# A change to a kernel

A Trainium2 kernel in raw Bass. Each change is traced through the code before it is run; then its result is given, and at the end why.

## The kernel

This version passes the check below. Parts that the changes do not touch are left out, as marked.

~~~python
import concourse.bass as bass
from concourse import mybir
from contextlib import ExitStack, contextmanager
P = 128
FINE = 8
KEY_ROWS = 3
SRC_BITS = 13
MOST_EQUAL = 15.0
STEPS = 10
ALPHA = 0.1
SLOPE = 0.2
EPS = 1e-5
BIG = 1e30
ONE, SCORE, DST1, SRC1, SRC = 128, 129, 130, 131, 132
ROW = 133
FP32, FP16, BF16 = mybir.dt.float32, mybir.dt.float16, mybir.dt.bfloat16
FP8, I32, U32, U16, U8 = mybir.dt.float8e4, mybir.dt.int32, mybir.dt.uint32, mybir.dt.uint16, mybir.dt.uint8
ALU = mybir.AluOpType
ACT = mybir.ActivationFunctionType
X = mybir.AxisListType.X
# ... lines 21 to 23 left out
        self.nodes, self.edges = n_nodes, n_edges
        self.EP = max(p for p in range(1, P + 1) if n_edges % p == 0)
        self.ET = n_edges // self.EP
        self.CH = max(c for c in range(1, 26) if self.ET % (2 * c) == 0)
        self.W = -(-n_nodes // P)
        mean = n_edges * P / n_nodes
        self.CAP = int(-(-(mean + 5 * mean ** 0.5) // P))
# ... lines 31 to 38 left out
class Chain:
    def __init__(self, eng, sem):
        self.eng, self.sem, self.n = eng, sem, 0
    def add(self, ins):
        ins.then_inc(self.sem, 1)
        self.n = self.n + 1
    def wait(self):
        self.eng.wait_ge(self.sem, self.n)
    def link(self, ins):
        self.add(ins)
        self.wait()
    @contextmanager
    def loop(self, trips, per):
        start = self.n
        with self.eng.Fori(0, trips) as i:
            self.n = start + i * per
            counted = Counted(self, per)
            yield i
            counted.check()
        self.n = start + trips * per
class Counted:
    def __init__(self, chain, per):
        self.chain, self.per, self.calls = chain, per, 0
        self.add = chain.add
        chain.add = self.counting
# ... lines 64 to 69 left out
def scratch(nc, name, shape, dtype):
    return nc.dram_tensor(name, shape, dtype)
def constants(nc, sb, s):
    c = {}
    c["row"] = sb("c_row", [P, P], FP32)
# ... lines 75 to 79 left out
    c["before"] = sb("c_before", [P, P], FP32)
    c["we"] = sb("c_we", [P, P], FP32)
# ... lines 82 to 84 left out
def slots_phase(nc, s, c, k, src, dst, att_w, att_b):
    ctx = ExitStack()
    with ctx:
        def sb(name, shape, dt):
            return ctx.enter_context(nc.sbuf_tensor(name, shape, dt))
        def sem(name):
            return ctx.enter_context(nc.semaphore(name))
        EP, ET, W = s.EP, s.ET, s.W
# ... lines 93 to 99 left out
        slot = [sb("slot_d", [EP, ET], FP32), sb("slot_s", [EP, ET], FP32)]
        own = sb("own_order", [EP, ET], FP32)
# ... lines 102 to 105 left out
        first = [sb("first_d", [P, W], FP32), sb("first_s", [P, W], FP32)]
# ... lines 107 to 110 left out
        most = sb("most", [P, 8], FP32)
# ... lines 112 to 122 left out
        start8i = sb("start8i", [P, s.FG], I32)
        row8i = sb("row8i", [P, s.FG], I32)
# ... lines 125 to 128 left out
        ps_deg = ctx.enter_context(nc.psum_tensor("ps_deg", [P, 512], FP32))
        ps = [ctx.enter_context(nc.psum_tensor(f"ps_tot{i}", [P, 512], FP32)) for i in range(4)]
        loaded, consts, own_dve, hots, hist, summed, totals = (
            sem("sl_loaded"), sem("sl_consts"), sem("sl_dve"), sem("sl_hots"), sem("sl_hist"),
# ... lines 133 to 140 stand in the diff
            d = dst.rearrange("(p t) -> p t", t=ET)
            eng.dma_start(ends[0][:, 0:ET], d).then_inc(loaded, 16)
            eng.dma_start(ends[0][0:EP - 1, ET:ET + 1], d[1:EP, 0:1], allow_slow_non_contiguous=True).then_inc(loaded, 16)
            eng.dma_start(ends[1][:, 0:ET], src.rearrange("(p t) -> p t", t=ET)).then_inc(loaded, 16)
            w2 = att_w.rearrange("(a n) -> a n", a=2)
            eng.dma_start(c["wn"][:, :], w2[0:1, :].broadcast_to([P, P])).then_inc(loaded, 16)
            eng.dma_start(c["we"][:, :], w2[1:2, :].broadcast_to([P, P])).then_inc(loaded, 16)
            eng.dma_start(c["b"][:, :], att_b.rearrange("(a n) -> a n", a=1).broadcast_to([P, 1])).then_inc(loaded, 16)
            eng.wait_ge(keyed, 1)
            flat = k["keys"].rearrange("r c -> (r c)")
            eng.dma_start(flat[0:s.edges].rearrange("(p t) -> p t", t=ET), key[:, :]).then_inc(stored, 16)
            eng.dma_start(flat[s.edges:s.KR * P].rearrange("(a n) -> a n", a=1), tail[:, :]).then_inc(stored, 16)
# ... lines 153 to 170 left out
            iota(k["wcol"][:, :], [[1, W]], 0, 0)
        N_CONSTS = 13
        @block.vector
# ... lines 174 to 179 stand in the diff
            for n in range(2):
                ch.add(eng.memset(slot[n][:, :], 0.0))
            ch.add(eng.memset(onesw[:, :], 1.0))
# ... lines 183 to 185 left out
            ch.add(eng.memset(most[:, :], 0.0))
# ... lines 187 to 191 left out
            ch.add(eng.tensor_scalar(c["before"][:, :], c["row"][:, :], c["col"][:, 0:1], None, ALU.is_gt))
# ... lines 193 to 198 left out
            eng.wait_ge(loaded, 16 * 6)
# ... lines 200 to 202 left out
                ch.add(eng.tensor_scalar(k["end1"][n][:, :], ends[n][:, 0:ET], 1.0, None, ALU.add))
            ch.link(eng.tensor_scalar(tmp_i[:, :], ends[0][:, 0:ET], P - 1, None, ALU.bitwise_and))
            ch.add(eng.tensor_copy(low[:, :], tmp_i[:, :]))
            ch.add(eng.tensor_copy(k["src_i"][:, :], ends[1][:, 0:ET]))
            ch.link(eng.tensor_scalar(key[:, :], ends[0][:, 0:ET], SRC_BITS, None, ALU.logical_shift_left))
            eng.tensor_tensor(key[:, :], key[:, :], ends[1][:, 0:ET], ALU.bitwise_or).then_inc(keyed, 1)
# ... lines 209 to 215 left out
            eng.drain().then_inc(totals, 1)
            n_ch = ET // (2 * s.CH)
            with ch.loop(n_ch, 0) as i:
                for b in range(2):
                    eng.wait_ge(hist, i * 2 + b + 1)
                    cols = slice(None), bass.ds((i * 2 + b) * s.CH, s.CH)
# ... lines 222 to 227 left out
            eng.wait_ge(summed, 2)
# ... lines 229 to 247 left out
                ch.link(eng.scalar_tensor_tensor(k["slot"][n][:, :], slot[n][:, :], k["flags"][0:EP, 0:1],
                                                 own[:, :], ALU.mult, ALU.add))
# ... lines 250 to 252 left out
            eng.wait_ge(summed, 3)
# ... lines 254 to 264 left out
        def _(eng):
            eng.sem_inc(hist, 2)
# ... lines 267 to 270 left out
            eng.matmul(ps[2][:, 0:1], c["ones"][:, :], most[:, 0:1], start=True, stop=True).then_inc(summed, 2)
            n_ch = ET // (2 * s.CH)
            def chunk(b, n, first, last):
                eng.wait_ge(hots, 2 * n + 2)
                for t in range(s.CH):
                    m = eng.matmul(ps_deg[:, 0:W], hot_lo[:, b, t, :], hot_hi[:, b, t, :],
                                   start=first and t == 0, stop=last and t == s.CH - 1)
                m.then_inc(hist, 1)
            chunk(0, 0, True, False)
            chunk(1, 1, False, n_ch == 1)
            if n_ch > 1:
                if n_ch > 2:
                    with eng.Fori(1, n_ch - 1) as i:
                        chunk(0, i * 2, False, False)
                        chunk(1, i * 2 + 1, False, False)
                chunk(0, 2 * n_ch - 2, False, False)
                chunk(1, 2 * n_ch - 1, False, True)
# ... lines 288 to 293 stand in the diff
    k["base8"] = sb("k_base8", [P, s.FG], FP32)
    k["deg"] = sb("k_deg", [P, s.W], FP32)
    k["deg0"] = sb("k_deg0", [P, s.W], FP32)
    k["keyrow"] = sb("k_keyrow", [P, KEY_ROWS, s.FG], I32)
    k["most8"] = sb("k_most8", [P, 1], FP32)
    k["flags"] = sb("k_flags", [P, 4], FP32)
    k["list"] = [scratch(nc, f"edge_list_{n}", [s.W * s.WS, ROW], FP32).ap() for n in ("dst", "src")]
    k["root"] = sb("k_root", [P, s.W], FP32)
    k["keep"] = sb("k_keep", [P, s.W], FP32)
    k["unscale"] = sb("k_unscale", [P, 1], FP32)
    k["first_node"] = sb("k_first_node", [P, s.W], FP32)
    k["node_rows"] = scratch(nc, "node_rows", [s.W, 2, P], FP32).ap()
# ... lines 306 to 311 stand in the diff
    return k
def of_edges(nc, sb, s, k):
# ... lines 314 to 396 stand in the diff
        def sb(name, shape, dt):
            return ctx.enter_context(nc.sbuf_tensor(name, shape, dt))
        def sem(name):
            return ctx.enter_context(nc.semaphore(name))
        W, FG, FC, R = s.W, s.FG, s.FC, KEY_ROWS
# ... lines 402 to 404 left out
        key = sb("a_key", [P, FG, R, P], I32)
# ... lines 406 to 413 left out
        cols = sb("a_cols", [P, FC], FP16)
# ... lines 415 to 418 left out
        most = sb("a_most", [P, 4], FP32)
        allmost = sb("a_allmost", [P, 4], FP32)
        flat = lambda t: t[:, :, :, :].rearrange("p g r e -> p (g r e)")
        psum = [ctx.enter_context(nc.psum_tensor(f"a_ps{i}", [P, 512], FP32)) for i in range(RING)]
        pst = [ctx.enter_context(nc.psum_tensor(f"a_pst{i}", [P, 512], FP32)) for i in range(2)]
        gathered, consts, own_dve, ready, turn, copied = (
            sem("ad_gathered"), sem("ad_consts"), sem("ad_dve"), sem("ad_ready"), sem("ad_turn"), sem("ad_copied"))
        begun = sem("ad_begun")
        hot, built, evicted, summed, most_ready, most_all = (
# ... lines 428 to 430 left out
        block = ctx.enter_context(nc.Block())
# ... lines 432 to 439 left out
        def _(eng):
# ... lines 441 to 444 left out
            for g in range(FG):
                for r in range(R):
                    eng.indirect_dma_start(
                        key[:, g, r, :], None, k["keys"],
                        bass.IndirectOffsetOnAxis(ap=k["keyrow"][:, r, g:g + 1], axis=0)).then_inc(gathered, 16)
            eng.wait_ge(most_ready, 1)
            eng.partition_all_reduce(allmost[:, :], most[:, :], P, bass.bass_isa.ReduceOp.max).then_inc(most_all, 1)
        @block.vector
        def _(eng):
# ... lines 454 to 460 left out
            eng.tensor_copy(flat(lowf), flat(tmp)).then_inc(ready, 1)
# ... lines 462 to 467 left out
            ch.wait()
# ... lines 469 to 473 left out
            eng.tensor_tensor(flat(column), flat(column), flat(inside), ALU.add).then_inc(ready, 1)
# ... lines 475 to 488 left out
            eng.wait_ge(summed, W)
            ch.add(eng.tensor_reduce(most[:, 0:1], sums[:, :], X, ALU.max))
            eng.tensor_copy(most[:, 1:2], k["most8"][:, :]).then_inc(most_ready, 1)
            eng.wait_ge(most_all, 1)
# ... lines 493 to 499 left out
        def _(eng):
            eng.sem_inc(built, RING)
# ... lines 502 to 505 left out
            def body(j, b, visit):
                for g in range(G):
                    n = j * G + g
                    eng.wait_ge(hot, n + 1)
                    eng.wait_ge(evicted, n + 1)
                    for r in range(R):
                        m = eng.matmul(psum[g % RING][:, 0:FC], hot_low[:, g % RING, r, :], hot_col[:, g % RING, r, :],
                                       start=r == 0, stop=r == R - 1)
                    m.then_inc(built, 1)
            windows(eng, body)
        @block.scalar
        def _(eng):
            eng.sem_inc(copied, 2)
# ... lines 519 to 521 left out
            eng.sem_inc(evicted, RING)
            def body(j, b, visit):
                eng.wait_ge(stored[b], 16 * visit)
                eng.wait_ge(summed, j)
                for g in range(G):
                    n = j * G + g
                    eng.wait_ge(built, RING + n + 1)
                    eng.sem_inc(begun, 1)
# ... lines 530 to 533 left out
                eng.copy(sums[:, bass.ds(j * G, G)], part[b][:, :]).then_inc(summed, 1)
            windows(eng, body)
        @block.sync
        def _(eng):
            def body(j, b, visit):
                eng.wait_ge(evicted, RING + (j + 1) * G)
                eng.dma_start(k["adj"][bass.ds(j, 1), :, :].squeeze(0),
                              out8[b][:, :, :].rearrange("p w n -> p (w n)").bitcast(U32)).then_inc(stored[b], 16)
            windows(eng, body)
            for b in range(2):
                eng.wait_ge(stored[b], 16 * ((W + 1 - b) // 2))
# ... lines 545 to 550 left out
def prepare_phase(nc, s, c, k, v, x):
    ctx = ExitStack()
    with ctx:
        def sb(name, shape, dt):
            return ctx.enter_context(nc.sbuf_tensor(name, shape, dt))
        def sem(name):
            return ctx.enter_context(nc.semaphore(name))
        W = s.W
        inv_root = sb("p_inv_root", [P, W], FP32)
        most = sb("p_most", [P, 1], FP32)
        power = sb("p_power", [P, 1], FP32)
        scale = sb("p_scale", [P, 1], FP32)
        blank, loaded, rooted, own_dve, part, whole = (
# ... lines 564 to 567 left out
        block = ctx.enter_context(nc.Block())
        @block.sync
        def _(eng):
            eng.wait_ge(blank, 1)
            counts[0] = load_nodes(eng, s, z, x, loaded)
        @block.scalar
        def _(eng):
            eng.activation(k["root"][:, :], k["deg"][:, :], ACT.Sqrt).then_inc(rooted, 1)
        @block.gpsimd
        def _(eng):
            eng.wait_ge(part, 1)
            eng.partition_all_reduce(power[:, :], most[:, :], P, bass.bass_isa.ReduceOp.max).then_inc(whole, 1)
        @block.vector
        def _(eng):
            ch = Chain(eng, own_dve)
            eng.memset(z[:, W - 1, :], 0.0).then_inc(blank, 1)
# ... lines 584 to 587 left out
            eng.wait_ge(loaded, counts[0])
            ch.link(eng.tensor_tensor(z[:, :, :], z[:, :, :], wide(inv_root), ALU.mult))
            eng.tensor_reduce(most[:, :], z[:, :, :], XY, ALU.max, apply_absolute_value=True).then_inc(part, 1)
            eng.wait_ge(whole, 1)
            bits, sbits = power[:, :].bitcast(I32), scale[:, :].bitcast(I32)
# ... lines 593 to 595 left out
            ch.add(eng.tensor_scalar(k["unscale"][:, :].bitcast(I32), sbits, -1.0, float((127 + 127) << 23),
                                     ALU.mult, ALU.add))
            ch.link(eng.tensor_scalar(z[:, :, :], z[:, :, :], scale[:, 0:1], None, ALU.mult))
# ... lines 599 to 605 stand in the diff
            return ctx.enter_context(nc.sbuf_tensor(name, shape, dt))
        def sem(name):
            return ctx.enter_context(nc.semaphore(name))
        W, CAP = s.W, s.CAP
        NB = max([b for b in range(3, 8) if W % b == 0] or [4])
        visits = [W // NB + (b < W % NB) for b in range(NB)]
        z, z01, pieces = v["z"], v["z01"], v["pieces"]
        matrix = [sb(f"matrix{b}", [P, W, P], FP8) for b in range(NB)]
        part = [sb(f"z_part{b}", [P, P], FP32) for b in range(NB)]
        psum = [ctx.enter_context(nc.psum_tensor(f"z_ps{b}", [P, 512], FP32)) for b in range(NB)]
        loaded = [sem(f"ap_loaded{b}") for b in range(NB)]
        summed = [sem(f"ap_summed{b}") for b in range(NB)]
        added = [sem(f"ap_added{b}") for b in range(NB)]
        scaled, own_dve, updated = sem("ap_scaled"), sem("ap_dve"), sem("ap_updated")
        meta = sb("g_meta", [P, CAP, 3], FP32)
        gathered = sb("g_gathered", [P, CAP, P], FP32)
        hot = sb("g_hot", [P, CAP, P], FP32)
# ... lines 623 to 644 stand in the diff
                with eng.Fori(0, W) as w:
                    with eng.Fori(0, W) as ck:
                        body(step, ck, (step * W + w) * W + ck)
        @block.sync
# ... lines 649 to 671 stand in the diff
                def body(step, ck, q):
                    eng.wait_ge(g_meta, 16 * (q + 1))
                    eng.sem_inc(g_begun, 1)
                    for t in range(CAP):
                        eng.indirect_dma_start(gathered[:, t, :], None, k["z_rows"], bass.IndirectOffsetOnAxis(
# ... lines 677 to 689 stand in the diff
                    for w in range(W):
                        m = eng.matmul(out, matrix[b][:, w, :], pieces[par][:, w, :], start=False, stop=w == W - 1)
                    m.then_inc(summed[b], 1)
                steps(eng, body)
            with eng.Else():
                def body(step, ck, q):
                    eng.wait_ge(g_hot, q + 1)
                    eng.wait_ge(g_rows, 16 * CAP * (q + 1))
                    for t in range(CAP):
                        m = eng.matmul(psg[:, 0:P], hot[:, t, :], gathered[:, t, :], start=t == 0, stop=t == CAP - 1)
                    m.then_inc(g_sum, 1)
                chunks(eng, body)
        @block.scalar
# ... lines 703 to 710 stand in the diff
            with eng.Else():
# ... lines 712 to 717 stand in the diff
                    now = z[:, bass.ds(j, 1), :].squeeze(1)
                    new = pieces[1 - par][:, bass.ds(j, 1), :].squeeze(1)
# ... lines 720 to 742 stand in the diff
                            eng.wait_ge(g_own, own + 1)
                            eng.wait_ge(g_meta, 16 * (q + 1))
                            eng.tensor_tensor(hot[:, :, :], names[:, :].unsqueeze(1).broadcast_to([P, CAP, P]),
# ... lines 746 to 755 stand in the diff
                                          ALU.mult).then_inc(g_own, 1)
                        eng.tensor_scalar(names[:, :], names[:, :], float(P), None, ALU.add).then_inc(g_own, 1)
# ... lines 758 to 764 stand in the diff
            for b in range(2):
                body(2 * i + b, b, i)
    if trips % 2:
        body(trips - 1, 0, trips // 2)
def window_chunks(eng, s, k, body):
    with eng.If(eng.value_load(k["by_window"][0:1, 0:1], min_val=0, max_val=1) == 0):
        with eng.Fori(0, s.W) as w:
            ring(eng, s.W, lambda ck, b, i: body(w, ck, w * s.W + ck, b, w * ((s.W + 1 - b) // 2) + i))
    with eng.Else():
        eng.drain()
def maxima_phase(nc, s, c, k):
    ctx = ExitStack()
    with ctx:
        def sb(name, shape, dt):
            return ctx.enter_context(nc.sbuf_tensor(name, shape, dt))
        def sem(name):
            return ctx.enter_context(nc.semaphore(name))
        W, CAP = s.W, s.CAP
# ... lines 783 to 792 left out
        loaded = [sem(f"mx_loaded{b}") for b in range(2)]
        turns = [sem(f"mx_turns{b}") for b in range(2)]
        masks, reads, own_dve, final, turn, flat, stored = (
# ... lines 796 to 799 left out
        block = ctx.enter_context(nc.Block())
        @block.sync
        def _(eng):
            def body(w, ck, q, b, visit):
                eng.wait_ge(turns[b], 2 * visit)
                for n in range(2):
                    eng.dma_start(meta[b][:, n, :, :], listed[n][bass.ds(ck, 1), :, :, SCORE:SRC].squeeze(0))\
                       .then_inc(loaded[b], 16)
            window_chunks(eng, s, k, body)
            eng.wait_ge(flat, 1)
            eng.dma_start(k["node_rows"][:, 1, :], turned[0:W, :]).then_inc(stored, 16)
            eng.wait_ge(stored, 16)
        @block.vector
        def _(eng):
            ch = Chain(eng, own_dve)
            ch.link(eng.memset(best[:, :], -BIG))
            def body(w, ck, q, b, visit):
# ... lines 817 to 819 left out
                eng.wait_ge(loaded[b], 32 * (visit + 1))
# ... lines 821 to 836 left out
                now = best[:, bass.ds(w, 1)]
                ch.link(eng.tensor_tensor(now, now, new_best[:, :], ALU.max))
            window_chunks(eng, s, k, body)
            eng.drain().then_inc(final, 1)
            eng.wait_ge(turn, 1)
            eng.tensor_copy(turned[0:W, :], pst[0:W, 0:P]).then_inc(flat, 1)
        @block.tensor
        def _(eng):
            eng.sem_inc(reads, banks)
# ... lines 846 to 868 left out
def nodes_phase(nc, s, c, k, v, x):
    ctx = ExitStack()
    with ctx:
        def sb(name, shape, dt):
            return ctx.enter_context(nc.sbuf_tensor(name, shape, dt))
        def sem(name):
            return ctx.enter_context(nc.semaphore(name))
        W = s.W
# ... lines 877 to 880 left out
        loaded, own_dve, varied, rooted, scored, turn, flat, stored = (
# ... lines 882 to 885 left out
        block = ctx.enter_context(nc.Block())
        @block.sync
        def _(eng):
            counts[0] = load_nodes(eng, s, other, x, loaded)
            eng.wait_ge(flat, 1)
            eng.dma_start(k["node_rows"][:, 0, :], turned[0:W, :]).then_inc(stored, 16)
            eng.wait_ge(stored, 16)
        @block.scalar
        def _(eng):
            eng.wait_ge(varied, 1)
            eng.activation(var[:, :], var[:, :], ACT.Sqrt).then_inc(rooted, 1)
        @block.tensor
        def _(eng):
            eng.wait_ge(scored, 1)
            eng.transpose(pst[0:W, 0:P], score[:, :], c["ident"][:, :]).then_inc(turn, 1)
# ... lines 901 to 914 left out
def attention_phase(nc, s, c, k, v):
    ctx = ExitStack()
    with ctx:
        def sb(name, shape, dt):
            return ctx.enter_context(nc.sbuf_tensor(name, shape, dt))
        def sem(name):
            return ctx.enter_context(nc.semaphore(name))
        W, CAP = s.W, s.CAP
        T = 2 * CAP
        acc, total = v["z01"], v["total"]
        rows = [sb(f"t_rows{b}", [P, 2, CAP, ROW], FP32) for b in range(2)]
# ... lines 926 to 930 left out
        own = [sb(f"t_own{b}", [P, 2, CAP], FP32) for b in range(2)]
# ... lines 932 to 936 left out
        loaded = [sem(f"at_loaded{b}") for b in range(2)]
        summed = [sem(f"at_summed{b}") for b in range(2)]
        own_dve, gathered, scored, weighed, hot, read, added, begun, named, blank = (
# ... lines 940 to 943 left out
        block = ctx.enter_context(nc.Block())
        @block.sync
        def _(eng):
            def body(w, ck, q, b, visit):
                eng.wait_ge(summed[b], visit)
                for n in range(2):
                    eng.dma_start(rows[b][:, n, :, :].rearrange("p q f -> p (q f)"),
                                  listed[n][bass.ds(ck, 1), :, :].squeeze(0)).then_inc(loaded[b], 16)
                eng.dma_start(tables[b][:, :, :],
                              k["node_rows"][bass.ds(w, 1), :, :].broadcast_to([P, 2, P])).then_inc(loaded[b], 16)
            window_chunks(eng, s, k, body)
# ... lines 955 to 985 left out
        def _(eng):
            def body(w, ck, q, b, visit):
                eng.wait_ge(scored, q + 1)
                eng.activation(weight[b][:, :, :], score[b][:, :, :], ACT.Exp).then_inc(weighed, 1)
                eng.wait_ge(summed[b], visit + 1)
                eng.copy(sums[b][:, :], psum[b][:, 0:P + 1]).then_inc(read, 1)
            window_chunks(eng, s, k, body)
        @block.gpsimd
        def _(eng):
# ... lines 995 to 997 left out
            def body(w, ck, q, b, visit):
# ... lines 999 to 1012 left out
                now, now_total = acc[:, bass.ds(w, 1), :].squeeze(1), total[:, bass.ds(w, 1)]
# ... lines 1014 to 1017 left out
        def _(eng):
            def body(w, ck, q, b, visit):
                for t in range(T):
                    n, i = t // CAP, t % CAP
                    eng.wait_ge(hot, T * q + t + 1)
                    m = eng.matmul(psum[b][:, 0:P + 1], weights[:, n, i, :], rows[b][:, n, i, 0:P + 1],
                                   start=t == 0, stop=t == T - 1)
                m.then_inc(summed[b], 1)
            window_chunks(eng, s, k, body)
def by_three(eng, start, stop, body):
    rounds = (stop - start) // 3
# ... lines 1029 to 1037 left out
def windows_phase(nc, s, c, k, v):
    ctx = ExitStack()
    with ctx:
        def sb(name, shape, dt):
            return ctx.enter_context(nc.sbuf_tensor(name, shape, dt))
        def sem(name):
            return ctx.enter_context(nc.semaphore(name))
        W, CAP = s.W, s.CAP
# ... lines 1046 to 1048 left out
        rows = [sb(f"w_rows{b}", [P, 2, CAP, ROW], FP32) for b in range(3)]
        hot = [sb(f"w_hot{b}", [P, 2, CAP, P], BF16) for b in range(3)]
        lifted = [sb(f"w_lifted{b}", [P, 2, CAP], FP32) for b in range(3)]
        place = sb("w_place", [P, 2, CAP], BF16)
# ... lines 1053 to 1057 left out
        pair = sb("w_pair", [P, 2], FP32)
# ... lines 1059 to 1069 left out
        loaded = [sem(f"wi_loaded{b}") for b in range(3)]
        own_dve, hots, scored_a, scored_p, hot_turns, hot_copied, max_turns, max_read = (
            sem("wi_dve"), sem("wi_hots"), sem("wi_scored_a"), sem("wi_scored_p"), sem("wi_hot_turns"),
            sem("wi_hot_copied"), sem("wi_max_turns"), sem("wi_max_read"))
        tabled, paired, pair_read, ready, weighed, halves, weighted, copied, consts, begun = (
# ... lines 1075 to 1078 left out
        block = ctx.enter_context(nc.Block())
# ... lines 1080 to 1082 left out
        def _(eng):
            with eng.If(by_window(eng)):
                def body(w, b, visit):
                    eng.wait_ge(halves, 2 * w + 2)
                    for n in range(2):
                        eng.dma_start(rows[b][:, n, :, :].rearrange("p q f -> p (q f)"),
                                      listed[n][bass.ds(w, 1), :, :].squeeze(0)).then_inc(loaded[b], 16)
                by_three(eng, 0, W, body)
            with eng.Else():
                eng.drain()
# ... lines 1093 to 1096 left out
                ch.add(eng.tensor_copy(rowb[:, :], c["row"][:, :]))
# ... lines 1098 to 1107 left out
                        eng.tensor_scalar(lifted[b][:, n, :], rows[b][:, n, :, SCORE], k["lift"][:, 0:1], None,
                                          ALU.add)
# ... lines 1110 to 1122 left out
                    ch.link(eng.tensor_scalar(best[:, :], best[:, :], k["lift"][:, 0:1], pair[:, 0:1],
                                              ALU.subtract, ALU.add))
# ... lines 1125 to 1152 left out
                def body(w, b, visit):
                    ch.n = counted + w * PER
                    one_hot(*after(w, b, visit))
                    weigh(w, b, visit)
                    maxima(*after(w, b, visit))
# ... lines 1158 to 1190 left out
                def body(w, b, visit):
                    exponent(w)
                    spread(*after(w, b, visit))
                    take_sums(w - 1)
# ... lines 1195 to 1201 left out
        def _(eng):
            with eng.If(by_window(eng)):
                def body(w, b, visit):
                    eng.wait_ge(hots, 2 * w + 2)
                    eng.wait_ge(max_turns, NG * w + 1)
                    eng.sem_inc(begun, 1)
                    eng.tensor_tensor(scores[:, 1, :, :], hot[b][:, 1, :, :],
                                      lifted[b][:, 1, :].unsqueeze(2).broadcast_to([P, CAP, P]),
                                      ALU.mult).then_inc(scored_p, 1)
                by_three(eng, 0, W, body)
            with eng.Else():
                eng.drain()
        @block.tensor
        def _(eng):
            with eng.If(by_window(eng)):
                eng.wait_ge(consts, 1)
                eng.sem_inc(max_read, 3)
                eng.sem_inc(pair_read, 1)
                eng.sem_inc(halves, FREE)
                eng.sem_inc(max_turns, 1)
# ... lines 1222 to 1259 left out
                def body(w, b, visit):
                    turn(*after(w, b, visit))
                    look_up(*after(w, b, visit))
                    sum_up(w, b, visit)
                by_three(eng, 0, W - 1, body)
                sum_up(W - 1, (W - 1) % 3, (W - 1) // 3)
            with eng.Else():
                eng.drain()
def output_phase(nc, s, c, k, v, out):
    ctx = ExitStack()
    with ctx:
        def sb(name, shape, dt):
            return ctx.enter_context(nc.sbuf_tensor(name, shape, dt))
        def sem(name):
            return ctx.enter_context(nc.semaphore(name))
        W = s.W
# ... lines 1276 to 1278 left out
        own_dve, ready, gelu, varied, rooted, normed, stored = (
# ... lines 1280 to 1282 left out
        block = ctx.enter_context(nc.Block())
        @block.vector
        def _(eng):
# ... lines 1286 to 1297 left out
            eng.drain().then_inc(normed, 1)
        @block.scalar
        def _(eng):
            eng.wait_ge(ready, 1)
            eng.activation(t[:, :, :], t[:, :, :], ACT.Gelu).then_inc(gelu, 1)
            eng.wait_ge(varied, 1)
            eng.activation(var[:, :], var[:, :], ACT.Sqrt).then_inc(rooted, 1)
        @block.sync
        def _(eng):
            eng.wait_ge(normed, 1)
            full, rest = s.nodes // P, s.nodes % P
            eng.dma_start(out[0:full * P, :].rearrange("(w p) f -> p w f", p=P), t[:, 0:full, :]).then_inc(stored, 16)
            if rest:
                eng.dma_start(out[full * P:s.nodes, :], t[0:rest, full, :]).then_inc(stored, 16)
            eng.wait_ge(stored, 32 if rest else 16)
def gnn_kernel(nc, x, src, dst, edge_rows, att_w, att_b, out):
    s = Shapes(x.shape[0], src.shape[0])
    ctx = ExitStack()
    with ctx:
        def sb(name, shape, dt):
            return ctx.enter_context(nc.sbuf_tensor(name, shape, dt))
        c, k = constants(nc, sb, s), kept(nc, sb, s)
        v = {"z": sb("v_z", [P, s.W, P], FP32), "z01": sb("v_z01", [P, s.W, P], FP32),
             "score": sb("v_score", [P, s.W], FP32), "total": sb("v_total", [P, s.W], FP32)}
        with ExitStack() as steps:
            def sb_steps(name, shape, dt):
# ... lines 1324 to 1334 stand in the diff
        windows_phase(nc, s, c, k, v)
        output_phase(nc, s, c, k, v, out)
_INS = ["x", "src", "dst", "edge_attr_128", "L1_gnn_W_att_w", "L1_gnn_W_att_b"]
def kernel(**inputs):
# ... lines 1339 to 1348 left out
    shape = inputs["x"].shape
# ... lines 1350 to 1353 left out
~~~

## The check

Each version is built for the chip and then run in the instruction-level simulator with its race detector on. The run must end, and the outputs must be finite and agree with the reference within bounds. A version can fail by a data race, a semaphore race, a deadlock, NaN or inf, wrong values, a read of memory that it has not written, or a refusal by the build. The simulator fills memory that was never written with NaN and refuses most reads of bytes that still belong to an earlier tile.

## Change 1, to the kernel above

~~~diff
--- before.py
+++ after.py
@@ -133,8 +133,17 @@
             sem("sl_summed"), sem("sl_totals"))
         stored, keyed, degs = sem("sl_stored"), sem("sl_keyed"), sem("sl_degs")
         memd = sem("sl_memd")
+        zeros = sb("zeros", [P, s.CAP * ROW], FP32)
+        blank, zeroed = sem("sl_blank"), sem("sl_zeroed")
+        lists = [k["list"][n].rearrange("(w p q) f -> w p (q f)", p=P, q=s.CAP) for n in range(2)]
         block = ctx.enter_context(nc.Block())
-        n_loads = 8
+        @block.scalar
+        def _(eng):
+            eng.wait_ge(blank, 1)
+            with eng.Fori(0, W) as w:
+                for n in range(2):
+                    eng.dma_start(lists[n][bass.ds(w, 1), :, :].squeeze(0), zeros[:, :]).then_inc(zeroed, 16)
+            eng.wait_ge(zeroed, 16 * 2 * W)
         @block.sync
         def _(eng):
             eng.wait_ge(memd, 1)
@@ -174,6 +183,8 @@
         def _(eng):
             ch = Chain(eng, own_dve)
             eng.memset(ends[0][:, ET:ET + 1], 1 << SRC_BITS).then_inc(memd, 1)
+            eng.memset(k["spare_row"][:, :], 0)
+            eng.memset(zeros[:, :], 0.0).then_inc(blank, 1)
             ch.add(eng.memset(c["ones"][:, :], 1.0))
             ch.add(eng.memset(ones_e[:, :], 1.0))
             ch.add(eng.memset(k["flags"][:, :], 0.0))
@@ -288,6 +299,8 @@
             eng.wait_ge(degs, 1)
             eng.matmul(ps[3][:, 0:W], below[:, :], k["deg0"][:, :], start=True, stop=True)
             eng.matmul(ps[3][:, W:2 * W], group[:, :], k["deg0"][:, :], start=True, stop=True).then_inc(summed, 1)
+def credit(eng, k, row, sem):
+    eng.dma_start(k["spare"][row:row + 1, :], k["spare_row"][0:1, :]).then_inc(sem, 16)
 def kept(nc, sb, s):
     k = {}
     k["wcol"] = sb("k_wcol", [P, s.W], FP32)
@@ -306,6 +319,8 @@
     k["z_rows"] = scratch(nc, "z_rows", [s.PAD, P], FP32).ap()
     k["adj"] = scratch(nc, "adjacency", [s.W, P, s.W * P // 4], U32).ap()
     k["lift"] = sb("k_lift", [P, 1], FP32)
+    k["spare"] = scratch(nc, "spare", [4, 16], I32).ap()
+    k["spare_row"] = sb("k_spare", [1, 16], I32)
     k["dense"] = sb("k_dense", [P, 1], I32)
     k["by_window"] = sb("k_by_window", [P, 1], I32)
     k["keys"] = scratch(nc, "edge_keys", [s.KR, P], I32).ap()
@@ -314,83 +329,6 @@
     k["slot"] = [sb("k_slot_d", [s.EP, s.ET], I32), sb("k_slot_s", [s.EP, s.ET], I32)]
     k["end1"] = [sb("k_dst1", [s.EP, s.ET], FP32), sb("k_src1", [s.EP, s.ET], FP32)]
     k["src_i"] = sb("k_src_i", [s.EP, s.ET], I32)
-def scatter_phase(nc, s, c, k, edge_rows):
-    ctx = ExitStack()
-    with ctx:
-        def sb(name, shape, dt):
-            return ctx.enter_context(nc.sbuf_tensor(name, shape, dt))
-        def sem(name):
-            return ctx.enter_context(nc.semaphore(name))
-        EP, CH = s.EP, s.CH
-        pairs = s.ET // (2 * CH)
-        per_stage = 16 * 2 * CH
-        zeros = sb("zeros", [P, s.CAP * ROW], FP32)
-        stage = [sb(f"stage{b}", [EP, CH, ROW], FP32) for b in range(2)]
-        place = [sb(f"place{b}", [EP, 2, CH], I32) for b in range(2)]
-        product = sb("product", [EP, CH, P], FP32)
-        most = sb("most_score", [P, 1], FP32)
-        stage_most = sb("stage_most", [EP, 1], FP32)
-        all_most = sb("all_most_score", [P, 1], FP32)
-        most_ready, most_all = sem("sc_most"), sem("sc_most_all")
-        zeroed, blank, own_dve, begun = sem("sc_zeroed"), sem("sc_blank"), sem("sc_dve"), sem("sc_begun")
-        loaded = [sem(f"sc_loaded{b}") for b in range(2)]
-        filled = [sem(f"sc_filled{b}") for b in range(2)]
-        scattered = [sem(f"sc_scattered{b}") for b in range(2)]
-        rows = edge_rows.rearrange("(p t) f -> p t f", t=s.ET)
-        flat = [k["list"][n].rearrange("(w p q) f -> w p (q f)", p=P, q=s.CAP) for n in range(2)]
-        block = ctx.enter_context(nc.Block())
-        @block.sync
-        def _(eng):
-            eng.wait_ge(blank, 1)
-            with eng.Fori(0, s.W) as w:
-                for n in range(2):
-                    eng.dma_start(flat[n][bass.ds(w, 1), :, :].squeeze(0), zeros[:, :]).then_inc(zeroed, 16)
-            with eng.Fori(0, pairs) as i:
-                for b in range(2):
-                    eng.wait_ge(scattered[b], per_stage * i)
-                    eng.dma_start(stage[b][:, :, 0:P], rows[:, bass.ds((2 * i + b) * CH, CH), :]).then_inc(loaded[b], 16)
-        @block.vector
-        def _(eng):
-            ch = Chain(eng, own_dve)
-            eng.memset(zeros[:, :], 0.0).then_inc(blank, 1)
-            ch.add(eng.memset(most[:, :], 0.0))
-            for b in range(2):
-                ch.add(eng.memset(stage[b][:, :, ONE:ONE + 1], 1.0))
-            with ch.loop(pairs, 6) as i:
-                for b in range(2):
-                    cols = slice(None), bass.ds((2 * i + b) * CH, CH)
-                    eng.wait_ge(scattered[b], per_stage * i)
-                    for n in range(2):
-                        eng.tensor_copy(place[b][:, n, :], k["slot"][n][cols])
-                        eng.tensor_copy(stage[b][:, :, DST1 + n], k["end1"][n][cols])
-                    eng.tensor_copy(stage[b][:, :, SRC].bitcast(I32), k["src_i"][cols])
-                    eng.wait_ge(loaded[b], 16 * (i + 1))
-                    ch.link(eng.tensor_tensor(product[:, :, :], stage[b][:, :, 0:P],
-                                              c["we"][0:EP, :].unsqueeze(1).broadcast_to([EP, CH, P]), ALU.mult))
-                    eng.tensor_reduce(stage[b][:, :, SCORE], product[:, :, :], X, ALU.add).then_inc(filled[b], 1)
-                    eng.wait_ge(filled[b], i + 1)
-                    ch.link(eng.tensor_reduce(stage_most[:, :], stage[b][:, :, SCORE], X, ALU.max,
-                                              apply_absolute_value=True))
-                    ch.link(eng.tensor_tensor(most[0:EP, :], most[0:EP, :], stage_most[:, :], ALU.max))
-            eng.drain().then_inc(most_ready, 1)
-            eng.wait_ge(most_all, 1)
-            ch.link(eng.tensor_scalar(k["lift"][:, :], all_most[:, :], 2.0, 1.0, ALU.mult, ALU.add))
-        @block.gpsimd
-        def _(eng):
-            with eng.Fori(0, pairs) as i:
-                for b in range(2):
-                    eng.wait_ge(filled[b], i + 1)
-                    eng.wait_ge(zeroed, 16 * 2 * s.W)
-                    eng.sem_inc(begun, 1)
-                    for t in range(CH):
-                        for n in range(2):
-                            eng.indirect_dma_start(
-                                k["list"][n], bass.IndirectOffsetOnAxis(ap=place[b][:, n, t:t + 1], axis=0),
-                                stage[b][:, t, :], None).then_inc(scattered[b], 16)
-            eng.wait_ge(most_ready, 1)
-            eng.partition_all_reduce(all_most[:, :], most[:, :], P, bass.bass_isa.ReduceOp.max).then_inc(most_all, 1)
-            for b in range(2):
-                eng.wait_ge(scattered[b], per_stage * pairs)
 def adjacency_phase(nc, s, c, k):
     ctx = ExitStack()
     with ctx:
@@ -599,7 +537,7 @@
             ch.add(eng.tensor_scalar(z01[:, :, :], z[:, :, :], ALPHA, None, ALU.mult))
             ch.link(eng.tensor_copy(pieces[:, :, 0:P], z[:, :, :]))
             ch.link(eng.tensor_tensor(pieces[:, :, P:2 * P], z[:, :, :], pieces[:, :, 0:P], ALU.subtract))
-def appnp_phase(nc, s, c, k, v):
+def appnp_phase(nc, s, c, k, v, edge_rows):
     ctx = ExitStack()
     with ctx:
         def sb(name, shape, dt):
@@ -623,22 +561,92 @@
         names = sb("g_names", [P, P], FP32)
         acc = sb("g_acc", [P, P], FP32)
         psg = ctx.enter_context(nc.psum_tensor("g_ps", [P, 512], FP32))
+        EP, rounds = s.EP, W // NB
+        ES = s.ET // STEPS
+        CHUNKS = rounds // 2 * 2 + 1
+        stride = ES // CHUNKS
+        last = ES - stride * (CHUNKS - 1)
+        assert s.ET % STEPS == 0 and stride > 0
+        stage = [sb(f"stage{b}", [EP, last, ROW], FP32) for b in range(2)]
+        place = [sb(f"place{b}", [EP, 2, last], I32) for b in range(2)]
+        product = sb("product", [EP, last, P], FP32)
+        most = sb("most_score", [P, 1], FP32)
+        chunk_most = sb("chunk_most", [EP, 1], FP32)
+        all_most = sb("all_most_score", [P, 1], FP32)
+        begun_p, freed = sem("sc_begun_p"), sem("sc_freed")
+        most_ready, most_all, stage_dve, filled, begun, ones_set = (
+            sem("sc_most"), sem("sc_most_all"), sem("sc_dve"), sem("sc_filled"), sem("sc_begun"), sem("sc_ones"))
+        fetched = sem("sc_fetched")
+        scattered = sem("sc_scattered")
+        edges = edge_rows.rearrange("(p t) f -> p t f", t=s.ET)
         g_saved, g_meta, g_rows, g_hot, g_sum, g_used, g_done, g_own, g_begun = (
             sem("ge_saved"), sem("ge_meta"), sem("ge_rows"), sem("ge_hot"), sem("ge_sum"), sem("ge_used"),
             sem("ge_done"), sem("ge_own"), sem("ge_begun"))
         block = ctx.enter_context(nc.Block())
         def is_dense(eng):
             return eng.value_load(k["dense"][0:1, 0:1], min_val=0, max_val=1) == 1
-        def steps(eng, body):
+        def steps(eng, body, chunk=None):
             with eng.Fori(0, STEPS // 2) as pair:
                 for par in range(2):
                     step = pair * 2 + par
-                    if W >= NB:
-                        with eng.Fori(0, W // NB) as i:
-                            for b in range(NB):
-                                body(step, par, i * NB + b, b, step * visits[b] + i)
+                    def one_chunk(i, u, size):
+                        if chunk:
+                            chunk(step * CHUNKS + i, step * ES + i * stride, size, (par * CHUNKS + u) % 2)
+                    def nb_windows(i):
+                        for b in range(NB):
+                            body(step, par, i * NB + b, b, step * visits[b] + i)
+                    if rounds > 1:
+                        with eng.Fori(0, rounds // 2) as half:
+                            for u in range(2):
+                                one_chunk(half * 2 + u, u, stride)
+                                nb_windows(half * 2 + u)
+                    one_chunk(CHUNKS - 1, 0, last)
+                    if rounds % 2:
+                        nb_windows(rounds - 1)
                     for b in range(W % NB):
-                        body(step, par, W - W % NB + b, b, step * visits[b] + W // NB)
+                        body(step, par, W - W % NB + b, b, step * visits[b] + rounds)
+        def edge_chunks(eng, chunk):
+            with eng.Fori(0, STEPS // 2) as pair:
+                for par in range(2):
+                    step = pair * 2 + par
+                    if CHUNKS > 1:
+                        with eng.Fori(0, CHUNKS // 2) as half:
+                            for u in range(2):
+                                i = half * 2 + u
+                                chunk(step * CHUNKS + i, step * ES + i * stride, stride, (par * CHUNKS + u) % 2)
+                    i = CHUNKS - 1
+                    chunk(step * CHUNKS + i, step * ES + i * stride, last, par * CHUNKS % 2)
+        def fetch(eng, n, first, size, b):
+            eng.wait_ge(freed, n + 1)
+            eng.dma_start(stage[b][:, 0:size, 0:P], edges[:, bass.ds(first, size), :]).then_inc(fetched, 16)
+        def fill(eng, n, first, size, b):
+            cols = slice(None), bass.ds(first, size)
+            now = stage[b][:, 0:size, :]
+            ch = Chain(eng, stage_dve)
+            ch.n = n * 3 + 1
+            eng.wait_ge(freed, n + 1)
+            eng.sem_inc(begun, 1)
+            for side in range(2):
+                eng.tensor_copy(place[b][:, side, 0:size], k["slot"][side][cols])
+                eng.tensor_copy(now[:, :, DST1 + side], k["end1"][side][cols])
+            eng.tensor_copy(now[:, :, SRC].bitcast(I32), k["src_i"][cols])
+            eng.wait_ge(fetched, 16 * (n + 1))
+            ch.link(eng.tensor_tensor(product[:, 0:size, :], now[:, :, 0:P],
+                                      c["we"][0:EP, :].unsqueeze(1).broadcast_to([EP, size, P]), ALU.mult))
+            eng.tensor_reduce(now[:, :, SCORE], product[:, 0:size, :], X, ALU.add).then_inc(filled, 1)
+            eng.wait_ge(filled, n + 1)
+            ch.link(eng.tensor_reduce(chunk_most[:, :], now[:, :, SCORE], X, ALU.max, apply_absolute_value=True))
+            ch.link(eng.tensor_tensor(most[0:EP, :], most[0:EP, :], chunk_most[:, :], ALU.max))
+        def scatter(eng, n, first, size, b):
+            eng.wait_ge(filled, n + 1)
+            eng.sem_inc(begun_p, 1)
+            for e in range(size):
+                for side in range(2):
+                    eng.indirect_dma_start(
+                        k["list"][side], bass.IndirectOffsetOnAxis(ap=place[b][:, side, e:e + 1], axis=0),
+                        stage[b][:, e, :], None).then_inc(scattered, 16)
+            eng.wait_ge(scattered, 2 * 16 * (first + size))
+            eng.sem_inc(freed, 1)
         def chunks(eng, body, step_start=lambda step: None):
             with eng.Fori(0, STEPS) as step:
                 step_start(step)
@@ -649,23 +657,27 @@
         def _(eng):
             with eng.If(is_dense(eng)):
                 def body(step, par, j, b, visit):
-                    eng.wait_ge(summed[b], visit)
+                    eng.wait_ge(summed[b], visit + 1)
                     eng.dma_start(matrix[b][:, :, :].rearrange("p w n -> p (w n)").bitcast(U32),
                                   k["adj"][bass.ds(j, 1), :, :].squeeze(0)).then_inc(loaded[b], 16)
-                steps(eng, body)
+                steps(eng, body, lambda *chunk: fetch(eng, *chunk))
             with eng.Else():
+                edge_chunks(eng, lambda *chunk: fetch(eng, *chunk))
+                eng.wait_ge(freed, 2 + STEPS * CHUNKS)
                 listed = k["list"][0].rearrange("(w p q) f -> w p q f", p=P, q=CAP)
                 def step_start(step):
-                    eng.wait_ge(g_done, step * W)
+                    eng.wait_ge(g_done, step * W + 1)
                     eng.dma_start(k["z_rows"].rearrange("(w p) f -> p w f", p=P), z[:, :, :]).then_inc(g_saved, 16)
                 def body(step, ck, q):
                     eng.wait_ge(g_saved, 16 * (step + 1))
-                    eng.wait_ge(g_used, q)
+                    eng.wait_ge(g_used, q + 1)
                     eng.dma_start(meta[:, :, :], listed[bass.ds(ck, 1), :, :, DST1:SRC + 1].squeeze(0))\
                        .then_inc(g_meta, 16)
                 chunks(eng, body, step_start)
         @block.gpsimd
         def _(eng):
+            eng.sem_inc(freed, 2)
+            edge_chunks(eng, lambda *chunk: scatter(eng, *chunk))
             with eng.If(is_dense(eng)):
                 eng.drain()
             with eng.Else():
@@ -677,13 +689,19 @@
                             ap=meta[:, t, 2:3].bitcast(I32), axis=0)).then_inc(g_rows, 16)
                 chunks(eng, body)
                 eng.wait_ge(g_rows, 16 * CAP * STEPS * W * W)
+            eng.wait_ge(most_ready, 1)
+            eng.partition_all_reduce(all_most[:, :], most[:, :], P, bass.bass_isa.ReduceOp.max).then_inc(most_all, 1)
         @block.tensor
         def _(eng):
+            eng.sem_inc(updated, 1)
+            for b in range(NB):
+                eng.sem_inc(summed[b], 1)
+                eng.sem_inc(added[b], 1)
             with eng.If(is_dense(eng)):
                 def body(step, par, j, b, visit):
-                    eng.wait_ge(updated, step * W)
+                    eng.wait_ge(updated, step * W + 1)
                     eng.wait_ge(loaded[b], 16 * (visit + 1))
-                    eng.wait_ge(added[b], visit)
+                    eng.wait_ge(added[b], visit + 1)
                     out = psum[b][:, 0:2 * P]
                     eng.matmul(out, c["ident16"][:, :], pieces[par][:, bass.ds(j, 1), :].squeeze(1),
                                start=True, stop=False)
@@ -703,8 +721,8 @@
         def _(eng):
             with eng.If(is_dense(eng)):
                 def body(step, par, j, b, visit):
-                    eng.wait_ge(summed[b], visit + 1)
-                    eng.wait_ge(added[b], visit)
+                    eng.wait_ge(summed[b], visit + 2)
+                    eng.wait_ge(added[b], visit + 1)
                     eng.activation(part[b][:, :], psum[b][:, P:2 * P], ACT.Copy,
                                    scale=k["keep"][:, bass.ds(j, 1)]).then_inc(scaled, 1)
                 steps(eng, body)
@@ -712,6 +730,10 @@
                 eng.drain()
         @block.vector
         def _(eng):
+            eng.memset(most[:, :], 0.0).then_inc(stage_dve, 1)
+            for b in range(2):
+                eng.memset(stage[b][:, :, ONE:ONE + 1], 1.0)
+            eng.sem_inc(own_dve, 1)
             with eng.If(is_dense(eng)):
                 def body(step, par, j, b, visit):
                     n = step * W + j
@@ -720,23 +742,26 @@
                     eng.wait_ge(scaled, n + 1)
                     eng.scalar_tensor_tensor(now, psum[b][:, 0:P], k["keep"][:, bass.ds(j, 1)], part[b][:, :],
                                              ALU.mult, ALU.add).then_inc(added[b], 1)
-                    eng.wait_ge(added[b], visit + 1)
+                    eng.wait_ge(added[b], visit + 2)
                     eng.tensor_tensor(now, now, z01[:, bass.ds(j, 1), :].squeeze(1), ALU.add).then_inc(own_dve, 1)
-                    eng.wait_ge(own_dve, 2 * n + 1)
+                    eng.wait_ge(own_dve, 2 * n + 2)
                     eng.tensor_copy(new[:, 0:P], now).then_inc(own_dve, 1)
-                    eng.wait_ge(own_dve, 2 * n + 2)
+                    eng.wait_ge(own_dve, 2 * n + 3)
                     eng.tensor_tensor(new[:, P:2 * P], now, new[:, 0:P], ALU.subtract).then_inc(updated, 1)
-                steps(eng, body)
+                steps(eng, body, lambda *chunk: fill(eng, *chunk))
             with eng.Else():
+                edge_chunks(eng, lambda *chunk: fill(eng, *chunk))
+                for ours in (g_own, g_done, g_used):
+                    eng.sem_inc(ours, 1)
                 per = 1 + 4 * W
                 with eng.Fori(0, STEPS) as step:
                     eng.wait_ge(g_saved, 16 * (step + 1))
-                    eng.wait_ge(g_own, step * per)
+                    eng.wait_ge(g_own, step * per + 1)
                     eng.tensor_copy(names[:, :], c["row1"][:, :]).then_inc(g_own, 1)
                     with eng.Fori(0, W) as w:
-                        own = step * per + 1 + 4 * w
+                        own = step * per + 2 + 4 * w
                         eng.wait_ge(g_own, own)
-                        eng.wait_ge(g_done, step * W + w)
+                        eng.wait_ge(g_done, step * W + w + 1)
                         eng.memset(acc[:, :], 0.0).then_inc(g_own, 1)
                         with eng.Fori(0, W) as ck:
                             q = (step * W + w) * W + ck
@@ -746,10 +771,10 @@
                                               meta[:, :, 0:1].broadcast_to([P, CAP, P]),
                                               ALU.is_equal).then_inc(g_hot, 1)
                             eng.wait_ge(g_sum, q + 1)
-                            eng.wait_ge(g_used, q)
+                            eng.wait_ge(g_used, q + 1)
                             eng.tensor_tensor(acc[:, :], acc[:, :], psg[:, 0:P], ALU.add).then_inc(g_used, 1)
                         now = z[:, bass.ds(w, 1), :].squeeze(1)
-                        eng.wait_ge(g_used, (step * W + w + 1) * W)
+                        eng.wait_ge(g_used, (step * W + w + 1) * W + 1)
                         eng.tensor_tensor(acc[:, :], acc[:, :], now, ALU.add).then_inc(g_own, 1)
                         eng.wait_ge(g_own, own + 2)
                         eng.tensor_scalar(acc[:, :], acc[:, :], k["keep"][:, bass.ds(w, 1)], None,
@@ -758,7 +783,10 @@
                         eng.wait_ge(g_own, own + 4)
                         eng.tensor_tensor(now, acc[:, :], z01[:, bass.ds(w, 1), :].squeeze(1),
                                           ALU.add).then_inc(g_done, 1)
-                    eng.wait_ge(g_done, (step + 1) * W)
+                    eng.wait_ge(g_done, (step + 1) * W + 1)
+            eng.drain().then_inc(most_ready, 1)
+            eng.wait_ge(most_all, 1)
+            eng.tensor_scalar(k["lift"][:, :], all_most[:, :], 2.0, 1.0, ALU.mult, ALU.add)
 def ring(eng, trips, body):
     if trips > 1:
         with eng.Fori(0, trips // 2) as i:
@@ -1324,11 +1352,10 @@
                 return steps.enter_context(nc.sbuf_tensor(name, shape, dt))
             of_edges(nc, sb_steps, s, k)
             slots_phase(nc, s, c, k, src, dst, att_w, att_b)
-            scatter_phase(nc, s, c, k, edge_rows)
             adjacency_phase(nc, s, c, k)
             v["pieces"] = [sb_steps(f"v_pieces{n}", [P, s.W, 2 * P], FP16) for n in range(2)]
             prepare_phase(nc, s, c, k, v, x)
-            appnp_phase(nc, s, c, k, v)
+            appnp_phase(nc, s, c, k, v, edge_rows)
         nodes_phase(nc, s, c, k, v, x)
         maxima_phase(nc, s, c, k)
         attention_phase(nc, s, c, k, v)
~~~

### Trace

1. The hunks, in diff order.
- `slots_phase`: adds `zeros` [P, CAP*133] FP32, semaphores `blank` and `zeroed`, and a scalar block that zeroes both lists in DRAM. The unused `n_loads` goes.
- Vector block there: memsets of `k["spare_row"]` and `zeros`.
- `credit`, `k["spare"]` and `k["spare_row"]` are added.
- `scatter_phase` is removed, with `loaded[b]`, `scattered[b]`, `filled[b]`, `zeroed`, and its SBUF.
- `appnp_phase`: takes `edge_rows`; adds `stage`, `place`, `product`, `most`, and the semaphores `freed`, `fetched`, `filled`, `scattered`, `stage_dve`.
- `steps` is regrouped by pairs of rounds and calls a chunk; `edge_chunks`, `fetch`, `fill` and `scatter` are new.
- The sync, gpsimd, tensor, scalar and vector blocks get these calls, initial credits, and counts raised by one.
- The top level drops the scatter call and passes `edge_rows`.

2. Zeroing. `eng.memset(zeros[:, :], 0.0).then_inc(blank, 1)` precedes the scalar `wait_ge(blank, 1)`. Each window issues two DMAs of +16, and `wait_ge(zeroed, 16 * 2 * W)` asks for exactly the full sum, so no partial count is used. The scatters come phases later. `spare_row` is read only by `credit`, which nothing printed calls. Whether the left-out lines of the phase hold another scalar block is not visible.

3. Regrouped `steps`. Take `rounds = 8`: `CHUNKS = 9`. The half loop covers rounds 0..7 with chunks 0..7, then chunk 8 runs. Take `rounds = 7`: halves cover 0..5, chunk 6 runs, then `nb_windows(6)`. Take `rounds = 1`: one chunk, then round 0. All windows are visited once, in order, and `W % NB` keeps `step * visits[b] + rounds`. Edges: `stride * (CHUNKS - 1) + last = ES`, so each step covers ES columns, and ten steps cover ET. The assertion needs `ET % 10 == 0`; the edge count is not printed.

4. Buffer parity. CHUNKS is odd, and `n = step * CHUNKS + i`. For step 0, n = 0, 1, ..., 8 gives b = 0, 1, ..., 0. Step 1 begins with n = 9 and `(1 * 9 + 0) % 2 = 1`. Its last chunk has n = 17, `par * CHUNKS % 2 = 1`. Step 2 begins with n = 18, b = 0. So b equals n % 2 throughout.

5. Can a buffer be overwritten early? `sem_inc(freed, 2)` is the credit. Fetch 0 needs 1, fetch 1 needs 2, fetch 2 needs 3. Value 3 follows `wait_ge(scattered, 2 * 16 * (first + size))` of chunk 0, the exact total of all scatters issued so far. Gpsimd issues nothing of chunk 1 before that wait. Buffer 0 is therefore free before fetch 2, and a single `scattered` suffices.

6. Vector counts. `most` memset brings `stage_dve` to 1. In chunk n the chain starts at 3n + 1 and makes three links: 3n + 2, 3n + 3, 3n + 4, which is the next start. `product` is rewritten in chunk n + 1 only after `wait_ge(filled, n + 1)` of chunk n. The ONE columns are set earlier on the same engine and are disjoint from all later writes; the scatters wait for `filled`, whose producer follows a `stage_dve` link. The memsets themselves increment nothing. The Trainium skill gives VectorE a strict FIFO queue and a start held by DRAIN, but calls a same-engine read after write unsafe; the reader here is a DMA behind several later waited instructions.

7. Raised dense counts. Tensor adds 1 to `updated`, each `summed[b]` and each `added[b]`. At visit 0 sync waits for `summed[b] >= 1`, scalar for `summed[b] >= 2` and `added[b] >= 1`. Can the vector increment of `added[b]` meet the wait meant for the credit? It follows `scaled`, which follows `summed[b] >= 2`, which follows tensor's credits. `own_dve` starts at 1: window n = 0 waits 2 then 3; window n = 1 waits 4 then 5. These close.

8. Raised sparse counts. `g_own` begins at 1; `names` takes it to 2, which equals `own` for step 0, w = 0. Four increments per window give 6 at w = 1. With `per = 1 + 4 * W` step 1 waits for `per + 1`, correct. `g_used` and `g_done` have one constant credit each, and sync waits for `q + 1` and `step * W + 1`. Only one `meta` load is outstanding. Closed.

9. Does the interleaving deadlock? Sync at fetch n waits for scatter n - 2, which needs fill n - 2. Vector reaches fill n - 2 after windows whose matrix loads sync issued before fetch n. Vector at fill n needs fetch n, issued before the windows that follow it. No cycle appears.

10. The count on `fetched`. The writer is `eng.dma_start(stage[b][:, 0:size, 0:P], edges[:, bass.ds(first, size), :]).then_inc(fetched, 16)`. The reader is `eng.wait_ge(fetched, 16 * (n + 1))`. Can two fetches be in flight at once? In the sparse path sync has fetch 0 and fetch 1 back to back, and `freed = 2` passes both `wait_ge(freed, 1)` and `wait_ge(freed, 2)`. Nothing waits for fetch 0 before fetch 1 is issued.

11. In the dense path fetch 0 is followed by matrix loads of the first round. Their condition is `summed[b] >= visit + 1`, met by tensor's credit at visit 0. Sync then issues fetch 1 with no wait on `fetched`. In the middle, fetch n + 1 needs `freed >= n + 2`, meaning scatter n - 1 has ended; that says nothing of fetch n. Windows between the two need earlier matmuls and updates, which only bind vector up to before fill n for the deeply buffered loads: at the first round no such bound exists at all.

12. Fill 0 waits for `fetched >= 16`. The Trainium skill (DMA page) says that a transfer's engines finish independently, each posting +1, and that two DMAs in flight sharing one semaphore can fill each other's count, so it asks for one semaphore per in-flight slot. It also says completion is not FIFO per issuing engine. Thus 10 increments from fetch 0 and 6 from fetch 1 meet the wait while part of `stage[0]` is unlanded. The removed code had `loaded[b]` with `scattered[b]` gating, so one DMA per semaphore was outstanding. The new single semaphore loses that.

13. Does anything else order it? Fill 0's only wait on the fetch is this one; `product` reads `now[:, :, 0:P]` directly after. No `fetched` wait stands on sync. The ambiguity remains, in either branch.

14. End of the phase. Gpsimd has waited for all scatters before `most_ready`; `eng.drain()` precedes it on vector. `lift` is written last, with no semaphore, and is used in later phases; the visible earlier phases leave last writes the same way to the end of a block. Operands are SBUF and legal. Space growth in `appnp_phase` cannot be totalled from the printed lines.

15. Weighing. Counts, parity, buffer reuse and ordering of engines hold. The one fault is `fetched`, shared by two outstanding loads, so that a wait can be met by differing increments. It arises at fill 0 with fetch 1 already issuable, and the race detector should report it as a semaphore race. The stale read it permits is the same fault seen in memory, and ranks behind. The remaining doubt is whether the detector treats loads from one queue as ordered.

Verdict before the run: it fails with a semaphore race (chance of passing: 22 in 100).

### Result

The version failed with a semaphore race.

~~~text
SemaphoreRace: DVE (I-6981) waits for semaphore $166 sc_fetched >= 16, which can be met by SP (I-2679) (incremented it to 16) and also by SP (I-2751) (incremented it to 32): on hardware the wait may pass after either.
~~~

## Trying a fix

Step 12 found this fault: DVE's wait for `sc_fetched >= 16` is fill 0's, SP (I-2679) matches fetch 0 and SP (I-2751) fetch 1. Each buffer needs its own semaphore; its fetch n completes the count 16 * ((n - b) / 2 + 1), or 8 * (n + 2 - b).

~~~diff
--- before.py
+++ after.py
@@ -577,5 +577,5 @@
         most_ready, most_all, stage_dve, filled, begun, ones_set = (
             sem("sc_most"), sem("sc_most_all"), sem("sc_dve"), sem("sc_filled"), sem("sc_begun"), sem("sc_ones"))
-        fetched = sem("sc_fetched")
+        fetched = [sem(f"sc_fetched{b}") for b in range(2)]
         scattered = sem("sc_scattered")
         edges = edge_rows.rearrange("(p t) f -> p t f", t=s.ET)
@@ -619,5 +619,5 @@
         def fetch(eng, n, first, size, b):
             eng.wait_ge(freed, n + 1)
-            eng.dma_start(stage[b][:, 0:size, 0:P], edges[:, bass.ds(first, size), :]).then_inc(fetched, 16)
+            eng.dma_start(stage[b][:, 0:size, 0:P], edges[:, bass.ds(first, size), :]).then_inc(fetched[b], 16)
         def fill(eng, n, first, size, b):
             cols = slice(None), bass.ds(first, size)
@@ -631,5 +631,5 @@
                 eng.tensor_copy(now[:, :, DST1 + side], k["end1"][side][cols])
             eng.tensor_copy(now[:, :, SRC].bitcast(I32), k["src_i"][cols])
-            eng.wait_ge(fetched, 16 * (n + 1))
+            eng.wait_ge(fetched[b], 8 * (n + 2 - b))
             ch.link(eng.tensor_tensor(product[:, 0:size, :], now[:, :, 0:P],
                                       c["we"][0:EP, :].unsqueeze(1).broadcast_to([EP, size, P]), ALU.mult))
~~~

Chunks 0, 2, 4 wait for 16, 32, 48 on the first semaphore, and chunks 1, 3, 5 likewise on the second. Fetch n + 2 needs `freed >= n + 3`, which follows scatter n, `filled` and thus the wait of fill n, so it cannot meet that wait. One semaphore more is a small risk. The larger one is a later fault in the interleaved phase that this stop hid. Chance of passing: 77 in 100.

The patched version passed the check.

The run confirms that one count per buffer meets the check; on a chip the patched version was not run. It cures the fault: the next load into a buffer is issued only after the wait on the previous one. Nothing of the change is given up, since fetch 0 and fetch 1 may still be in flight together. `scattered` needs no such split, because gpsimd waits for its whole total.

## Why change 1 failed

Where a wait counts a DMA's increments, an increment that it does not count is safe only if it is ordered after the wait or after the increments counted; fetch 1's were ordered after neither. The Trainium skill's DMA page asks for one semaphore per in-flight slot. Before the change `loaded[b]`, gated by `scattered[b]`, gave that. A chip would be harmed too: the multiply into `product` could read partitions of `stage[0]` that have not landed.

The trace in hindsight. Steps 10 to 12 decided it, and they hold.

Step 14 is false where it says "the visible earlier phases leave last writes the same way": `prepare_phase` ends with `ch.link`, and the removed `scatter_phase` wrote `k["lift"]` under `ch.link`. The patched version leaves the unlinked `lift` write as it was, and it passed the simulator.

The result settles step 15's doubt: the checker does not treat these loads from one queue as ordered. The `ET % STEPS` assertion of step 3 rested on an edge count that is not printed; the build got past it. Step 2's possible further scalar block and step 14's space total rested on left-out lines.

To carry over. When a change merges per-buffer DMA semaphores into one, check whether each load that a wait does not count is ordered after that wait, or after the increments that the wait counts. If it is ordered after neither, give each in-flight buffer its own semaphore and its own count, or add such an order.
